# A change to a kernel

A Trainium2 kernel in raw Bass. Each change is traced through the code before it is run; then its result is given, and at the end why.

## The inputs

The reference program's inputs, by name, type and shape:

~~~text
x: float32 [8, 128, 256]
ctx_1024: float32 [8, 128, 128]
g_xattn: float32 [1]
g_ffn: float32 [1]
L0_xattn_Wq: float32 [256, 256]
L0_xattn_bq: float32 [256]
L0_xattn_Wk: float32 [128, 256]
L0_xattn_bk: float32 [256]
L0_xattn_Wv: float32 [128, 256]
L0_xattn_bv: float32 [256]
L0_xattn_Wkv_dca: float32 [128, 512]
L0_xattn_bkv_dca: float32 [512]
L0_xattn_qn_w: float32 [16]
L0_xattn_qn_b: float32 [16]
L0_xattn_kn_w: float32 [16]
L0_xattn_kn_b: float32 [16]
L0_xattn_kn_dca_w: float32 [16]
L0_xattn_kn_dca_b: float32 [16]
L0_xattn_Wo: float32 [256, 256]
L0_xattn_bo: float32 [256]
L0_ffn_W_up: float32 [1024, 256]
L0_ffn_b_up: float32 [1024]
L0_ffn_W_down: float32 [128, 1024]
L0_ffn_b_down: float32 [128]
L0_ffn_W_q: float32 [1024, 128]
L0_ffn_keys: float32 [8, 45, 2, 64]
L0_ffn_down_embed: float32 [2048, 128]
L0_ffn_up_embed: float32 [2048, 256]
~~~

## The kernel

This version passes the check below. Parts that the changes do not touch are left out, as marked.

~~~python
from contextlib import ExitStack
import concourse.bass as bass
from concourse import mybir
def gated_xattn_peer_kernel(
    nc: bass.Bass,
    x: bass.AP,
    x_t: bass.AP,
    y_t: bass.AP,
    gates: bass.AP,
    w_q: bass.AP,
    b_q: bass.AP,
    w_kv: bass.AP,
    b_kv: bass.AP,
    ln_wb: bass.AP,
    w_o: bass.AP,
    b_o: bass.AP,
    w_up_t: bass.AP,
    b_up: bass.AP,
    w_down_t: bass.AP,
    b_down: bass.AP,
    w_ret: bass.AP,
    keys_t: bass.AP,
# ... lines 23 to 26 left out
):
# ... lines 28 to 31 left out
    ALU = mybir.AluOpType
    ACT = mybir.ActivationFunctionType
    X = mybir.AxisListType.X
    P = 128
    B, S, D = x.shape
    DY, KEYS = y_t.shape[1:]
    DCA = 16
    MAIN = KEYS - DCA
    H, HD = 16, D // 16
    G = D // P
    HG = H // G
    DC = w_up_t.shape[1]
    NC = DC // P
    NK = keys_t.shape[2]
    NH, K = 8, 8
    HK = NH * K
    NE = 2048
    EC = NE // P
    PAIRS = P // 2
    QP = 16
    EPS_X, EPS_QK = 1e-5, 1e-6
    SCALE = HD ** -0.5
    ctx = ExitStack()
    with ctx:
        def sb(name, shape, dt=f32):
            return ctx.enter_context(nc.sbuf_tensor(name, shape, dt))
        def ps(name, shape, dt=f32):
            return ctx.enter_context(nc.psum_tensor(name, shape, dt))
        def sem(name):
            return ctx.enter_context(nc.semaphore(name))
# ... lines 62 to 64 left out
        side_mask = sb("side_mask", [P, 2])
# ... lines 66 to 71 left out
        bqkv = sb("bqkv", [P, 3 * D])
# ... lines 73 to 81 left out
        keys_sb = sb("keys_sb", [P, 8, NK])
        simw = sb("simw", [P, 2 * NH * NK])
        down_sb = sb("down_sb", [P, EC, P])
        up_sb = sb("up_sb", [P, EC, D])
# ... lines 86 to 90 left out
        def heads_area(i, h):
            return area[:, i * H * P:(i + 1) * H * P].rearrange("p (h c) -> p h c", h=h)
        def mask_area(i, a):
            return area[:, i * PAIRS * P // 2:(i + 1) * PAIRS * P // 2].bitcast(bf16).rearrange("p (a b) -> p a b", a=a)
# ... lines 95 to 98 left out
        SUM = HD
        o = 4 * H * P
        v_ext = area[:, o:o + B * H * 2 * (HD + 1)].rearrange("p (b h s d) -> p b h s d", b=B, h=H, s=2)
        o += B * H * 2 * (HD + 1)
        bv_side = area[:, o:o + 2 * D].rearrange("p (s n) -> p s n", s=2)
        o += 2 * D
        ctx_part = area[:, o:o + 2 * D].rearrange("p (h s d) -> p h s d", h=H, s=2)
        wq_sb = area2[:, 0:512].rearrange("p (g n) -> p g n", g=G)
# ... lines 107 to 113 left out
        wret_sb = area4[:, 0:1024].rearrange("p (c n) -> p c n", n=P)
# ... lines 115 to 177 left out
        bank = [ps(f"bank{i}", [P, 512]) for i in range(4)]
        wide = ps("wide", [P, 2048])
        bank += [wide[:, i * 512:(i + 1) * 512] for i in range(4)]
        bank = [b[:, :] for b in bank]
        made = {}
        def s(name):
            if name not in made:
                made[name] = ctx.enter_context(nc.semaphore(name))
            return made[name]
        def reuse(eng, name, count):
            if not isinstance(count, int) or count > 0:
                eng.wait_ge(s(name), count)
        def wait_apart(eng, name):
            eng.sem_inc(s(name), 1)
        class Chain:
            def __init__(self, eng, name):
                self.eng, self.sem, self.base, self.n = eng, s(name), 0, 0
            def link(self, ins, meanwhile=None):
                self.n += 1
                ins.then_inc(self.sem, 1)
                if meanwhile:
                    meanwhile()
                self.eng.wait_ge(self.sem, self.base + self.n)
        def steps(eng, body, ahead, chain=None, behind=0):
            for t in range(-ahead, 1 + behind):
                n0 = chain.n if chain else 0
                body(t)
            count = chain.n - n0 if chain else 0
            before = chain.base + chain.n if chain else 0
            with eng.Fori(1 + behind, B - ahead) as t:
                if chain:
                    chain.base, chain.n = t * count + (before - (1 + behind) * count), 0
                body(t)
                assert not chain or chain.n == count
            if chain:
                chain.base, chain.n = before + (B - ahead - 1 - behind) * count, 0
            for t in range(B - ahead, B + behind):
                body(t)
        def there(t):
            return not isinstance(t, int) or 0 <= t < B
        sides = ((0, 0, MAIN), (1, MAIN, KEYS))
        z_bank = (5, 6, 3, 4)
        pair_bank = (5, 6, 7, 5)
        block = ctx.enter_context(nc.Block())
        @block.sync
        def _(sp):
            def load_tile(t):
                reuse(sp, "v_ps", t)
                sp.dma_start(x_tile[:, :, :], x_t[bass.ds(t, 1)].rearrange("a p g n -> (a p) g n")).then_inc(s("tile_in"), 16)
                sp.dma_start(y_main[:, 0:MAIN], y_t[bass.ds(t, 1), :, 0:MAIN].rearrange("a p n -> (a p) n")).then_inc(s("tile_in"), 16)
                sp.dma_start(y_dca[:, MAIN:P], y_t[bass.ds(t, 1), :, MAIN:P].rearrange("a p n -> (a p) n")).then_inc(s("tile_in"), 16)
            sp.dma_start(wq_sb[:, :, :], w_q.rearrange("(g p) n -> p g n", p=P)).then_inc(s("wqkv_in"), 16)
            sp.dma_start(wkv_sb[:, :, :], w_kv.rearrange("a p n -> p a n")).then_inc(s("wqkv_in"), 16)
            sp.dma_start(bqkv[:, 0:D], b_q.unsqueeze(0).broadcast_to([P, D])).then_inc(s("wqkv_in"), 16)
            sp.dma_start(bqkv[0:MAIN, D:3 * D], b_kv[0:1, :].broadcast_to([MAIN, 2 * D])).then_inc(s("wqkv_in"), 16)
            sp.dma_start(bqkv[MAIN:P, D:3 * D], b_kv[1:2, :].broadcast_to([DCA, 2 * D])).then_inc(s("wqkv_in"), 16)
            sp.dma_start(x1[:, :, :], x.rearrange("b p n -> p b n")).then_inc(s("x_in"), 16)
            sp.wait_ge(s("y_zero"), 2)
            load_tile(0)
            sp.dma_start(gate_in[:, :], gates.unsqueeze(0).broadcast_to([P, 2])).then_inc(s("gate_in"), 16)
            sp.dma_start(bo_t[:, :], b_o.unsqueeze(0).broadcast_to([P, D])).then_inc(s("gate_in"), 16)
            sp.dma_start(wb[:, :], ln_wb).then_inc(s("wb_in"), 16)
            sp.dma_start(wo_sb[:, :, :], w_o.rearrange("(g p) n -> p g n", p=P)).then_inc(s("wo_in"), 16)
            sp.dma_start(wup_sb[:, :, :], w_up_t.rearrange("(g p) n -> p g n", p=P)).then_inc(s("ffn_in"), 16)
            sp.dma_start(bup_sb[:, :], b_up).then_inc(s("ffn_in"), 16)
            sp.dma_start(wdown_sb[:, :, :], w_down_t.rearrange("(c p) n -> p c n", p=P)).then_inc(s("ffn_in"), 16)
            sp.dma_start(bdown_sb[:, :], b_down).then_inc(s("ffn_in"), 16)
            sp.dma_start(wret_sb[:, :, :], w_ret.rearrange("(c p) n -> p c n", p=P)).then_inc(s("ret_in"), 16)
            sp.dma_start(keys_sb[:, :, :], keys_t).then_inc(s("ret_in"), 16)
            sp.dma_start(down_sb[:, :, :], down_t.rearrange("p (c r) -> p c r", r=P)).then_inc(s("ret_in"), 16)
            sp.dma_start(up_sb[:, :, :], up.rearrange("(c r) n -> r c n", r=P)).then_inc(s("ret_in"), 16)
            with sp.Fori(1, B) as t:
                load_tile(t)
            def spread_lo(t):
                row = lo_scratch[bass.ds(t, 1)]
                sp.wait_ge(s("lo_ready"), t + 1)
                for side in range(2):
                    sp.dma_start(row[:, :, side, :].rearrange("a j k -> (a j) k"),
                                 lo_bf[side * PAIRS:(side + 1) * PAIRS, :]).then_inc(s("lo_stored"), 16)
                sp.wait_ge(s("lo_stored"), (t + 1) * 32)
                reuse(sp, "pick_r_ready", t)
                sp.dma_start(lo_all[:, :, :].rearrange("p a b -> p (a b)"),
                             row.rearrange("a j s k -> a (j s k)").broadcast_to([P, PAIRS * P])).then_inc(s("lo_all_in"), 16)
            def store(t):
                sp.wait_ge(s("y_ready"), t + 1)
                sp.dma_start(out[bass.ds(t, 1)].rearrange("a p n -> (a p) n"), y_out[:, :]).then_inc(s("y_stored"), 16)
            def experts(t):
                if there(t + 2):
                    spread_lo(t + 2)
                if there(t):
                    store(t)
            steps(sp, experts, 2)
            sp.wait_ge(s("y_stored"), 16 * B)
# ... lines 271 to 294 left out
            pool.tensor_tensor(x1[:, :, :], x1[:, :, :], bo_t[:, :].unsqueeze(1).broadcast_to([P, B, D]), ALU.add).then_inc(s("x1_ready"), 1)
# ... lines 296 to 304 left out
            def rstd_x1(t):
                pool.wait_ge(s("var1_ready"), t + 1)
                reuse(pool, "xn1_ready", t)
                pool.tensor_tensor(rstd1[:, :], var1[:, :], minus_half[:, 0:1], ALU.pow).then_inc(s("rstd1_ready"), 1)
            def attention(t):
                if there(t - 1):
                    rstd_x1(t - 1)
                if there(t + 1):
                    diagonals(t + 1)
# ... lines 314 to 317 left out
        def _(act):
# ... lines 319 to 321 left out
            def squares(t):
                act.wait_ge(s("qk_ready"), t + 1)
                reuse(act, "qk_ss_ready", t)
                act.activation(qk_sq[:, :, :], qk[:, :, :], ACT.Square).then_inc(s("qk_sq_ready"), 1)
# ... lines 326 to 334 left out
            def exps(t):
                for g in range(G):
                    hs = slice(g * HG, (g + 1) * HG)
                    act.wait_ge(s("shifted_ready"), G * t + g + 1)
                    reuse(act, "prob_t_ps", G * t + (g + 1 - G))
                    act.activation(prob[:, hs, :], shifted[:, hs, :], ACT.Exp, scale=SCALE).then_inc(s("prob_ready"), 1)
# ... lines 341 to 347 left out
            def take_ctx(t):
                act.wait_ge(s("ctx_t_ps"), t + 1)
                reuse(act, "attn_ps", t)
                act.activation(ctx_t[:, :, :].rearrange("p g c -> p (g c)"), bank[3][:, 0:D], ACT.Copy).then_inc(s("ctx_t_ready"), 1)
            def take_xn1(t):
                act.wait_ge(s("xn1_t_ps"), t + 1)
                act.activation(xn1_t[:, :, bass.ds(t * P, P)], bank[3][:, 0:D].rearrange("p (g c) -> p g c", c=P),
                               ACT.Copy).then_inc(s("xn1_t_ready"), 1)
            def attention(t):
                if there(t):
                    exps(t)
# ... lines 359 to 362 left out
                if there(t):
                    take_prob(t)
                if there(t - 1):
                    take_xn1(t - 1)
                if there(t):
                    take_ctx(t)
            steps(act, attention, 2, behind=1)
            act.wait_ge(s("ffn_in"), 64)
            act.wait_ge(s("simw_ps"), 2)
            for side in range(2):
                for odd in range(2):
                    act.activation(simw[:, side * NH * NK:(side + 1) * NH * NK].rearrange("p (h o k) -> p h o k", o=2, k=NK)[:, :, odd, :],
                                   bank[3 + side + 2 * odd][:, 0:NH // 2 * NK].rearrange("p (h k) -> p h k", k=NK), ACT.Copy).then_inc(s("simw_ready"), 1)
            def silu_up(t, half):
                reuse(act, "down_ps", t)
                act.wait_ge(s("up_ps"), 2 * t + half + 1)
                for c in range(NC // 2):
                    i = half * NC // 2 + c
                    last = act.activation(h_t[:, i, :], bank[3 + half][:, c * P:(c + 1) * P], ACT.Silu, bias=bup_sb[:, i:i + 1])
                last.then_inc(s("h_t_ready"), 1)
            def take_hp(t):
                act.wait_ge(s("down_ps"), t + 1)
                act.activation(hp_t[:, bass.ds(t * P, P)], bank[2][:, 0:P], ACT.Identity, bias=bdown_sb[:, 0:1]).then_inc(s("hp_ready"), 1)
                reuse(act, "sim_ps", t)
                act.activation(hp[:, :], bank[2][:, 0:P], ACT.Identity, bias=bdown_sb[:, 0:1]).then_inc(s("hp_ready"), 1)
            def part_z(t, part, q):
                left = ("z_ps", "z_rest_ps", "z_low_ps")[part]
                if part == q == 0:
                    reuse(act, "z_sel_ps", 4 * t)
                act.wait_ge(s(left), 4 * t + q + 1)
                act.activation(z_part[:, part, :, 4 * q:4 * q + 4].rearrange("p t c -> p c t"),
                               bank[z_bank[q]].rearrange("p (c t) -> p c t", t=P),
                               ACT.Copy).then_inc(s(("z_top_ready", "z_mid_ready", "z_low_ready")[part]), 1)
            def exp_best(t):
                act.wait_ge(s("bshift_ready"), t + 1)
                reuse(act, "by_token_ready", t)
                act.activation(bexp[:, :, :], bshift[:, :, :], ACT.Exp).then_inc(s("bexp_ready"), 1)
# ... lines 400 to 408 left out
            def tanh_act(t):
                act.wait_ge(s("act_in_ready"), t + 1)
                reuse(act, "wt_hi_ready", t)
                act.activation(act_tanh[:, :], act_in[:, :], ACT.Tanh, scale=0.5).then_inc(s("act_tanh_ready"), 1)
# ... lines 413 to 421 left out
            def numbers(t):
                act.wait_ge(s("part_ready"), t + 1)
                reuse(act, "by_k_ps", t)
                act.activation(by_token[:, 0, :, :], part_u[:, 0:1, :].broadcast_to([P, 2, HK]), ACT.Copy)
                act.activation(by_token[:, 1, 0, :], part_u[:, 1, :], ACT.Copy)
                act.activation(by_token[:, 1, 1, :], part_u[:, 1, :], ACT.Copy, bias=float(EC)).then_inc(s("numbers_ready"), 1)
            def experts(t):
                if there(t + 2):
                    silu_up(t + 2, 0)
                if there(t):
                    tanh_act(t)
                if there(t + 2):
                    silu_up(t + 2, 1)
                if there(t + 1):
                    part_z(t + 1, 0, 0)
                    part_z(t + 1, 0, 1)
                if there(t + 2):
                    take_hp(t + 2)
                if there(t + 1):
                    for part, q in ((1, 0), (1, 1), (0, 2), (2, 0), (2, 1), (0, 3)):
                        part_z(t + 1, part, q)
                    take_by_k(t + 1)
                if there(t):
                    take_wt(t, 0)
                    take_wt(t, 1)
                if there(t + 1):
                    part_z(t + 1, 1, 2)
                    part_z(t + 1, 1, 3)
                if there(t):
                    take_wt(t, 2)
                    take_wt(t, 3)
                if there(t + 1):
                    part_z(t + 1, 2, 2)
                    part_z(t + 1, 2, 3)
                if there(t + 2):
                    exp_best(t + 2)
                    numbers(t + 2)
            steps(act, experts, 2)
        @block.vector
        def _(dve):
            chain = Chain(dve, "dve_step")
            link = chain.link
            dve.wait_ge(s("wqkv_in"), 80)
            tensors = [wq_sb[:, 0, :], wq_sb[:, 1, :], wkv_sb[:, 0, 0:D], wkv_sb[:, 1, 0:D], bqkv[:, 0:D], bqkv[:, D:2 * D]]
            tensors = [a.rearrange("p (h d) -> p h d", d=HD) for a in tensors]
            for i, a in enumerate(tensors):
                last = dve.tensor_reduce(means[:, i, :], a, X, ALU.add)
            link(last)
            link(dve.tensor_scalar(means[:, :, :], means[:, :, :], 1.0 / HD, None, ALU.mult))
            for i, a in enumerate(tensors):
                last = dve.tensor_tensor(a, a, means[:, i, :].unsqueeze(2).broadcast_to([P, H, HD]), ALU.subtract)
            last.then_inc(s("wqk_ready"), 1)
            dve.wait_ge(s("side_mask_ready"), 1)
            for side in range(2):
                dve.tensor_scalar(bv_side[:, side, :], bqkv[:, 2 * D:3 * D], side_mask[:, side:side + 1], None, ALU.mult)
            dve.tensor_copy(v_ext[:, :, :, :, SUM].rearrange("p b h s -> p (b h) s"), side_mask[:, :].unsqueeze(1).broadcast_to([P, B * H, 2]))
            dve.wait_ge(s("mean_ps"), 1)
            for g in range(G):
                last = dve.tensor_tensor(wq_sb[:, g, :], wq_sb[:, g, :], bank[0][:, 0:D], ALU.subtract)
            last.then_inc(s("wq_ready"), 1)
            dve.wait_ge(s("x_in"), 16)
            for t in range(B):
                last = dve.bn_stats(xstat[:, t, :], x1[:, t, :])
            link(last)
            for t in range(B):
                last = dve.bn_aggr(xmv[:, t, :], xstat[:, t, :])
            link(last)
            dve.tensor_scalar(xvar[:, :], xmv[:, :, 1], EPS_X, None, ALU.add).then_inc(s("xvar_ready"), 1)
            dve.wait_ge(s("gate_ready"), 1)
            dve.wait_ge(s("ident_ready"), 1)
            dve.tensor_scalar(minus_ident[:, :], ident[:, :], -1.0, None, ALU.mult).then_inc(s("minus_ident_ready"), 1)
            dve.tensor_scalar(half_gate[:, :], gate[:, 1:2], 0.5, None, ALU.mult)
            dve.tensor_scalar(bo_t[:, :], bo_t[:, :], gate[:, 0:1], None, ALU.mult).then_inc(s("bo_ready"), 1)
            def bias_qkv(t):
                dve.wait_ge(s("qk_ps"), t + 1)
# ... lines 497 to 518 left out
            def norm_qk(t):
                reuse(dve, "qk_t_ps", t)
                dve.tensor_tensor(qkn[:, :, :], qk[:, :, :], root[:, :].unsqueeze(2).broadcast_to([P, 2 * H, HD]),
                                  ALU.mult).then_inc(s("qkn_ready"), 1)
# ... lines 523 to 535 left out
            def take_context(t):
                pv = [bank[1 + g][:, 0:HG * 2 * (HD + 1)].rearrange("p (h s d) -> p h s d", h=HG, s=2) for g in range(G)]
                for g in range(G):
                    dve.wait_ge(s("pv_ps"), G * t + g + 1)
                    last = dve.reciprocal(rsum[:, g * HG:(g + 1) * HG, :], pv[g][:, :, :, SUM])
                link(last)
                for g in range(G):
                    hs = slice(g * HG, (g + 1) * HG)
                    reuse(dve, "ctx_ready", t)
                    last = dve.tensor_tensor(ctx_part[:, hs, :, :], pv[g][:, :, :, 0:HD],
                                             rsum[:, hs, :].unsqueeze(3).broadcast_to([P, HG, 2, HD]), ALU.mult)
                last.then_inc(s("pv_read"), 1)
                dve.wait_ge(s("pv_read"), t + 1)
                reuse(dve, "ctx_t_ps", t)
                dve.tensor_tensor(ctx_sb[:, :].rearrange("p (h d) -> p h d", d=HD), ctx_part[:, :, 0, :], ctx_part[:, :, 1, :],
                                  ALU.add).then_inc(s("ctx_ready"), 1)
            def residual(t):
                row = x1[:, bass.ds(t, 1), :]
                dve.wait_ge(s("attn_ps"), t + 1)
                dve.scalar_tensor_tensor(row, bank[0][:, 0:D].unsqueeze(1), gate[:, 0:1], row, ALU.mult, ALU.add).then_inc(s("x1_done"), 1)
                dve.wait_ge(s("x1_done"), t + 1)
                wait_apart(dve, "dve_passed")
                link(dve.bn_stats(stat1[:, :], row.rearrange("p a n -> p (a n)")))
                wait_apart(dve, "dve_passed")
                link(dve.bn_aggr(mv1[:, :], stat1[:, :]))
                reuse(dve, "rstd1_ready", t)
                dve.tensor_scalar(var1[:, :], mv1[:, 1:2], EPS_X, None, ALU.add).then_inc(s("var1_ready"), 1)
            def norm_x1(t):
                dve.wait_ge(s("rstd1_ready"), t + 1)
                reuse(dve, "xn1_t_ps", t)
                dve.tensor_scalar(xn1[:, :].unsqueeze(1), x1[:, bass.ds(t, 1), :], mv1[:, 0:1], rstd1[:, :], ALU.subtract, ALU.mult).then_inc(s("xn1_ready"), 1)
            def attention(t):
                if there(t):
                    softmax_shift(t)
# ... lines 570 to 575 left out
                if there(t + 2):
                    var_qk(t + 2)
                    norm_qk(t + 2)
                if there(t):
                    take_context(t)
            dve.wait_ge(s("xrstd_ready"), 1)
            dve.wait_ge(s("x1_ready"), 1)
            steps(dve, attention, 2, chain, behind=1)
            def top_keys(t):
                dve.wait_ge(s("sim_ps"), t + 1)
                wait_apart(dve, "dve_passed")
                sims = [bank[side][:, h * NK:(h + 1) * NK] for side in range(2) for h in range(NH)]
                for i, sim in enumerate(sims):
                    last = dve.max(top_v[:, i, :], sim)
                link(last)
                wait_apart(dve, "dve_passed")
                for i, sim in enumerate(sims):
                    last = dve.max_index(top_i[:, i, :], top_v[:, i, :], sim)
                last.then_inc(s("top_ready"), 1)
                dve.tensor_tensor(sums[:, :, :, :], top_v[:, 0:NH, :].unsqueeze(3).broadcast_to([P, NH, K, K]),
                                  top_v[:, NH:2 * NH, :].unsqueeze(2).broadcast_to([P, NH, K, K]), ALU.add)
                dve.wait_ge(s("top_ready"), t + 1)
                link(dve.tensor_copy(top_f[:, :, :], top_i[:, :, :].rearrange("p g a -> p a g")))
                wait_apart(dve, "dve_passed")
            def top_experts(t):
                for h in range(NH):
                    last = dve.max(best[:, h, :], sums[:, h, :, :].rearrange("p a b -> p (a b)"))
                link(last)
                dve.tensor_tensor(bshift[:, :, :], best[:, :, :], best[:, :, 0:1].broadcast_to([P, NH, K]), ALU.subtract).then_inc(s("bshift_ready"), 1)
                for h in range(NH):
                    last = dve.max_index(pick[:, h, :], best[:, h, :], sums[:, h, :, :].rearrange("p a b -> p (a b)"))
                link(last)
                flat = pick[:, :, :].rearrange("p h k -> p (h k)")
                dve.tensor_scalar(pick2[:, 0, :], flat, 3, None, ALU.logical_shift_right)
                link(dve.tensor_scalar(pick2[:, 1, :], flat, K - 1, None, ALU.bitwise_and))
                link(dve.tensor_copy(pick2f[:, :].rearrange("p (k s h) -> p k s h", s=2, h=NH), pick2[:, :, :].rearrange("p s (h k) -> p k s h", k=K)))
                link(dve.tensor_tensor(one_hot[:, :, :], iota8[:, :, :], pick2f[:, :].unsqueeze(1).broadcast_to([P, K, 2 * HK]), ALU.is_equal))
                def sum_exps():
                    dve.wait_ge(s("bexp_ready"), t + 1)
                    dve.tensor_reduce(bsum[:, :], bexp[:, :, :], X, ALU.add)
                def invert_sums():
                    dve.reciprocal(brec[:, :], bsum[:, :])
                def probabilities():
                    reuse(dve, "by_k_ps", t)
                    for side in range(2):
                        last = dve.tensor_tensor(by_token[:, 2, side, :].rearrange("p (h k) -> p h k", k=K), bexp[:, :, :],
                                                 brec[:, :].unsqueeze(2).broadcast_to([P, NH, K]), ALU.mult)
                    last.then_inc(s("by_token_ready"), 1)
                link(dve.tensor_tensor(chosen[:, :, :].rearrange("p a (k g) -> p a k g", k=K), one_hot[:, :, :].rearrange("p a (k g) -> p a k g", k=K),
                                       top_f[:, :, :].unsqueeze(2).broadcast_to([P, K, K, 2 * NH]), ALU.mult))
                sum_exps()
                link(dve.tensor_reduce(side_i[:, :, :, :].rearrange("p k s h -> p (k s h)"), chosen[:, :, :].rearrange("p a x -> p x a"), X, ALU.add))
                invert_sums()
                link(dve.scalar_tensor_tensor(expert_u[:, :].rearrange("p (h k) -> p k h", k=K), side_i[:, :, 0, :], float(NK), side_i[:, :, 1, :],
                                              ALU.mult, ALU.add))
                reuse(dve, "numbers_ready", t)
                dve.tensor_scalar(part_u[:, 0, :], expert_u[:, :], P - 1, None, ALU.bitwise_and)
                dve.tensor_scalar(part_u[:, 1, :], expert_u[:, :], 7, None, ALU.logical_shift_right).then_inc(s("part_ready"), 1)
                probabilities()
                dve.wait_ge(s("part_ready"), t + 1)
                reuse(dve, "lo_stored", 32 * t)
                dve.tensor_copy(lo_bf[:, :], part_u[:, 0, :]).then_inc(s("lo_ready"), 1)
            def mask_rows(t):
                dve.wait_ge(s("lo_all_in"), 16 * (t + 1))
                reuse(dve, "z_sel_ps", 4 * t)
                dve.tensor_scalar(pick_r[:, :, :], lo_all[:, :, :], iota_p[:, 0:1], None, ALU.is_equal).then_inc(s("pick_r_ready"), 1)
            def mask_hi(t):
                dve.wait_ge(s("by_k_ready"), 4 * (t + 1))
                reuse(dve, "wt_hi_ready", t)
                dve.tensor_tensor(pick_hi[:, :, :], lo_hi_k[:, 1:2, :].broadcast_to([P, 2 * EC, PAIRS]), iota_hi[:, :, :],
                                  ALU.is_equal).then_inc(s("pick_hi_ready"), 1)
            def mask_k(t, quarter):
                rows = slice(quarter * P // 4, (quarter + 1) * P // 4)
                reuse(dve, "wt_e_ps", 4 * t)
                last = dve.tensor_tensor(pick_k[:, rows, :], lo_hi_k[:, 0:1, :].broadcast_to([P, P // 4, PAIRS]), iota_lo[:, rows, :], ALU.is_equal)
                if quarter == 3:
                    last.then_inc(s("pick_k_ready"), 1)
            def select_z(t):
                dve.wait_ge(s("pick_hi_ready"), t + 1)
                for q in range(4):
                    dve.wait_ge(s("z_sel_ps"), 4 * t + q + 1)
                    for side in range(2):
                        rows = slice(side * PAIRS, (side + 1) * PAIRS)
                        last = dve.tensor_tensor(z_sel[rows, q * QP:(q + 1) * QP, :],
                                                 bank[pair_bank[q]].rearrange("p (j s c) -> p j s c", s=2, c=EC)[rows, :, side, :],
                                                 pick_hi[rows, side * EC:(side + 1) * EC, q * QP:(q + 1) * QP].rearrange("p c j -> p j c"), ALU.mult)
                    last.then_inc(s("z_sel_read"), 1)
                dve.wait_ge(s("z_sel_read"), 4 * (t + 1))
                link(dve.tensor_reduce(z_k[:, :], z_sel[:, :, :], X, ALU.add))
                dve.tensor_tensor(act_in[:, :], z_k[:, :], prob_k[:, :], ALU.mult).then_inc(s("act_in_ready"), 1)
            def weights(t, meanwhile):
                meanwhile(0)
                dve.wait_ge(s("act_tanh_ready"), t + 1)
                link(dve.scalar_tensor_tensor(wt[:, :], act_tanh[:, :], 1.0, act_in[:, :], ALU.add, ALU.mult), lambda: meanwhile(1))
                link(dve.tensor_copy(wt_part[:, 0, :], wt[:, :]))
                link(dve.tensor_tensor(wt_rest[:, :], wt[:, :], wt_part[:, 0, :], ALU.subtract), lambda: meanwhile(2))
                link(dve.tensor_copy(wt_part[:, 1, :], wt_rest[:, :]))
                reuse(dve, "wt_e_ps", 4 * t)
                link(dve.tensor_tensor(wt_part[:, 2, :], wt_rest[:, :], wt_part[:, 1, :], ALU.subtract), lambda: meanwhile(3))
                for part in range(3):
                    last = dve.tensor_tensor(wt_hi[:, part, :, :], pick_hi[:, :, :],
                                             wt_part[:, part:part + 1, :].broadcast_to([P, 2 * EC, PAIRS]), ALU.mult)
                last.then_inc(s("wt_hi_ready"), 1)
            def finish(t):
                dve.wait_ge(s("out_ps"), t + 1)
                reuse(dve, "y_stored", 16 * t)
                dve.scalar_tensor_tensor(y_out[:, :].unsqueeze(1), bank[2][:, 0:D].unsqueeze(1), half_gate[:, 0:1], x1[:, bass.ds(t, 1), :],
                                         ALU.mult, ALU.add).then_inc(s("y_ready"), 1)
            def experts(t):
                if there(t):
                    select_z(t)
                    weights(t, lambda i: mask_k(t, i))
                if there(t + 1):
                    mask_rows(t + 1)
                    mask_hi(t + 1)
                if there(t + 2):
                    top_keys(t + 2)
                    top_experts(t + 2)
                if there(t):
                    finish(t)
            dve.wait_ge(s("iota_ready"), 1)
            steps(dve, experts, 2, chain)
        @block.tensor
        def _(pe):
            mm = pe.matmul
            def transpose(to, what):
                return pe.transpose(to, what, ident[:, :])
            def qkv(t):
# ... lines 704 to 708 left out
                for i, (to, done) in enumerate(((bank[1][:, D:2 * D], "qk_ps"), (bank[2][:, 0:D], "v_ps"))):
                    cols = slice(i * D, (i + 1) * D)
                    mm(to, y_main[:, :], wkv_sb[:, 0, cols], start=True, stop=False)
                    mm(to, y_dca[:, :], wkv_sb[:, 1, cols], start=False, stop=True).then_inc(s(done), 1)
            def turn_qk(t):
                flat = qkn[:, :, :].rearrange("p h d -> p (h d)")
                pe.wait_ge(s("qkn_ready"), t + 1)
                reuse(pe, "ctx_t_ready", t - 1)
                reuse(pe, "k_t_ready", 2 * t)
                for i in range(2 * G):
                    last = transpose(bank[3][:, i * P:(i + 1) * P], flat[:, i * P:(i + 1) * P])
                last.then_inc(s("qk_t_ps"), 1)
            def scores(t):
                pe.wait_ge(s("q_t_ready"), t + 1)
                for g in range(G):
                    pe.wait_ge(s("k_diag_ready"), G * t + g + 1)
                    reuse(pe, "prob_t_ready", G * t + (g + 1 - G))
                    for half in range(2):
                        last = mm(bank[4 + 2 * g + half], q_t[:, g, :],
                                  k_diag[:, g, half * HG // 2:(half + 1) * HG // 2, :].rearrange("p h c -> p (h c)"), start=True, stop=True)
                    last.then_inc(s("scores_ready"), 1)
# ... lines 730 to 735 left out
            def context(t):
                pe.wait_ge(s("v_ready"), min(t + 3, B) if isinstance(t, int) else t + 3)
                for g in range(G):
                    pe.wait_ge(s("prob_t_ready"), G * t + g + 1)
# ... lines 740 to 743 left out
            def turn_ctx(t):
                pe.wait_ge(s("ctx_ready"), t + 1)
                pe.wait_ge(s("k_t_ready"), 2 * min(t + 2, B) if isinstance(t, int) else 2 * (t + 2))
                reuse(pe, "xn1_t_ready", t)
                for g in range(G):
                    last = transpose(bank[3][:, g * P:(g + 1) * P], ctx_sb[:, g * P:(g + 1) * P])
                last.then_inc(s("ctx_t_ps"), 1)
            def project(t):
                pe.wait_ge(s("ctx_t_ready"), t + 1)
                reuse(pe, "x1_done", t)
                for g in range(G):
                    last = mm(bank[0][:, 0:D], ctx_t[:, g, :], wo_sb[:, g, :], start=g == 0, stop=g == G - 1)
                last.then_inc(s("attn_ps"), 1)
            def turn_xn1(t):
                pe.wait_ge(s("xn1_ready"), t + 1)
                pe.wait_ge(s("k_t_ready"), 2 * min(t + 3, B) if isinstance(t, int) else 2 * (t + 3))
                pe.wait_ge(s("ctx_t_ready"), t + 1)
                for g in range(G):
                    last = transpose(bank[3][:, g * P:(g + 1) * P], xn1[:, g * P:(g + 1) * P])
                last.then_inc(s("xn1_t_ps"), 1)
            def attention(t):
                if there(t + 2):
                    qkv(t + 2)
# ... lines 767 to 779 left out
            pe.wait_ge(s("ident_ready"), 1)
            pe.wait_ge(s("wqk_ready"), 1)
            pe.wait_ge(s("mean_w_ready"), 1)
            for g in range(G):
                last = mm(bank[0][:, 0:D], mean_w[:, :], wq_sb[:, g, :], start=g == 0, stop=g == G - 1)
            last.then_inc(s("mean_ps"), 1)
            pe.wait_ge(s("wq_ready"), 1)
            pe.wait_ge(s("wo_in"), 16)
            steps(pe, attention, 2, behind=1)
            pe.wait_ge(s("ret_in"), 64)
            pe.wait_ge(s("xn1_t_ready"), B)
            for i in range(2 * NH):
                rows = slice(i % 2 * (P // 2), (i % 2 + 1) * (P // 2))
                h = i % NH // 2
                last = mm(bank[3 + i // NH + i % 2 * 2][:, h * NK:(h + 1) * NK], wret_sb[rows, i // 2, :], keys_sb[rows, i // 2, :], start=True, stop=True)
                if i >= 2 * NH - 2:
                    last.then_inc(s("simw_ps"), 1)
            pe.wait_ge(s("ffn_in"), 64)
            pe.wait_ge(s("simw_ready"), 4)
            pe.wait_ge(s("minus_ident_ready"), 1)
            def layer_up(t):
                reuse(pe, "z_low_ready", 4 * (t - 1))
                for half in range(2):
                    for c in range(NC // 2):
                        i = half * NC // 2 + c
                        for d in range(G):
                            last = mm(bank[3 + half][:, c * P:(c + 1) * P], wup_sb[:, d, i * P:(i + 1) * P], xn1_t[:, d, bass.ds(t * P, P)],
                                      start=d == 0, stop=d == G - 1)
                    last.then_inc(s("up_ps"), 1)
# ... lines 809 to 811 left out
                reuse(pe, "y_ready", t - 2)
                for c in range(NC):
                    last = mm(bank[2][:, 0:P], wdown_sb[:, c, :], h_t[:, c, :], start=c == 0, stop=c == NC - 1)
                last.then_inc(s("down_ps"), 1)
            def similarities(t):
                pe.wait_ge(s("hp_ready"), 2 * (t + 1))
                reuse(pe, "top_ready", t)
                for side in range(2):
                    last = mm(bank[side][:, 0:NH * NK], hp[:, :], simw[:, side * NH * NK:(side + 1) * NH * NK], start=True, stop=True)
                last.then_inc(s("sim_ps"), 1)
            def inner(t, q):
                if q == 0:
                    reuse(pe, "z_sel_read", 4 * t)
# ... lines 825 to 832 left out
            def take_off(t, part, q):
                pe.wait_ge(s(("z_top_ready", "z_mid_ready")[part]), 4 * t + q + 1)
                mm(bank[z_bank[q]].rearrange("p (c t) -> p c t", t=P), minus_ident[:, :], z_part[:, part, :, 4 * q:4 * q + 4].rearrange("p t c -> p c t"),
                   start=False, stop=True, skip_group_check=True).then_inc(s(("z_rest_ps", "z_low_ps")[part]), 1)
# ... lines 837 to 844 left out
            def gather(t):
                pe.wait_ge(s("pick_r_ready"), t + 1)
                pe.wait_ge(s("z_low_ready"), 4 * (t + 1))
                reuse(pe, "wt_e_ready", 8 * t)
                for q in range(4):
                    if q == 3:
                        pe.wait_ge(s("z_sel_read"), 4 * t + 1)
                    for j in range(QP):
                        pair = q * QP + j
                        for part in range(3):
                            last = mm(bank[pair_bank[q]][:, j * 2 * EC:(j + 1) * 2 * EC].rearrange("p (s c) -> p s c", c=EC), pick_r[:, pair, :],
                                      z_part[:, part, :, :].rearrange("p (s j) c -> p s j c", s=2)[:, :, pair, :], start=part == 0, stop=part == 2)
                    last.then_inc(s("z_sel_ps"), 1)
# ... lines 858 to 867 left out
                    for part in range(3):
                        last = mm(bank[pair_bank[q]][:, j * 2 * EC:(j + 1) * 2 * EC], pick_k[:, :, pair], wt_hi[:, part, :, pair],
                                  start=part == 0, stop=part == 2)
                last.then_inc(s("wt_e_ps"), 1)
            def combine(t):
                pe.wait_ge(s("wt_e_ready"), 8 * (t + 1))
                pe.wait_ge(s("by_k_ready"), 4 * min(t + 2, B) if isinstance(t, int) else 4 * (t + 2))
                for c in range(EC):
                    last = mm(bank[2][:, 0:D], wt_e[:, c, :], up_sb[:, c, :], start=c == 0, stop=c == EC - 1)
                last.then_inc(s("out_ps"), 1)
            def experts(t):
                if there(t + 2):
                    layer_up(t + 2)
                if there(t + 1):
                    inner(t + 1, 0)
                    inner(t + 1, 1)
                if there(t + 2):
                    layer_down(t + 2)
                if there(t + 1):
                    take_off(t + 1, 0, 0)
                    take_off(t + 1, 0, 1)
                    inner(t + 1, 2)
                if there(t + 2):
                    similarities(t + 2)
                if there(t + 1):
                    take_off(t + 1, 1, 0)
                    take_off(t + 1, 1, 1)
                    inner(t + 1, 3)
                    turn_by_token(t + 1)
                if there(t):
                    scatter(t, 0)
                    scatter(t, 1)
                if there(t + 1):
                    take_off(t + 1, 0, 2)
                    take_off(t + 1, 0, 3)
                if there(t):
                    scatter(t, 2)
                    scatter(t, 3)
                if there(t + 1):
                    take_off(t + 1, 1, 2)
                    take_off(t + 1, 1, 3)
                if there(t):
                    combine(t)
                if there(t + 1):
                    gather(t + 1)
            steps(pe, experts, 2)
def kernel(**inputs):
    import numpy as np
    import concourse.bacc as bacc
    from concourse import mybir as _mybir
    from concourse.bass_utils import run_bass_kernel_spmd
    a = {k.removeprefix("L0_"): np.asarray(v) for k, v in inputs.items()}
    D, H, HD, P, DCA = 256, 16, 16, 128, 16
    def heads_apart(w):
        return w.reshape(*w.shape[:-1], H, 2, HD).swapaxes(-3, -2).reshape(*w.shape[:-1], 2 * D)
    xn = [a["xattn_qn_w"], a["xattn_qn_b"], a["xattn_kn_w"], a["xattn_kn_b"], a["xattn_kn_dca_w"], a["xattn_kn_dca_b"]]
    keys = a["ffn_keys"].transpose(2, 0, 3, 1)
    keys = keys.reshape(8, P, keys.shape[3]).transpose(1, 0, 2)
    laid = {
        "x": a["x"],
        "x_t": a["x"].reshape(8, P, D // P, P).transpose(0, 3, 2, 1),
        "y_t": a["ctx_1024"].swapaxes(1, 2),
        "gates": np.concatenate([a["g_xattn"], a["g_ffn"]]),
        "w_q": a["xattn_Wq"],
        "b_q": a["xattn_bq"],
        "w_kv": np.stack([heads_apart(np.concatenate([a["xattn_Wk"], a["xattn_Wv"]], 1)), a["xattn_Wkv_dca"]]),
        "b_kv": np.stack([heads_apart(np.concatenate([a["xattn_bk"], a["xattn_bv"]])), a["xattn_bkv_dca"]]),
        "ln_wb": np.stack([np.tile(v, P // HD) for v in xn], 1),
        "w_o": a["xattn_Wo"],
        "b_o": a["xattn_bo"],
        "w_up_t": a["ffn_W_up"].T,
        "b_up": a["ffn_b_up"].reshape(-1, P).T,
        "w_down_t": a["ffn_W_down"].T,
        "b_down": a["ffn_b_down"].reshape(P, 1),
        "w_ret": a["ffn_W_q"],
        "keys_t": keys,
        "down_t": a["ffn_down_embed"].T,
        "up": a["ffn_up_embed"],
    }
    nc = bacc.Bacc("TRN2", target_bir_lowering=False, num_devices=1)
    arrays, args = {}, []
    for name, v in laid.items():
        v = np.ascontiguousarray(v)
        arrays[name] = v
        args.append(nc.dram_tensor(name, v.shape, _mybir.dt.from_np(v.dtype), kind="ExternalInput").ap())
    scratch = nc.dram_tensor("lo_scratch", (8, 64, 2, 64), _mybir.dt.bfloat16, kind="Internal").ap()
    out = nc.dram_tensor("out", (8, P, D), _mybir.dt.float32, kind="ExternalOutput").ap()
    gated_xattn_peer_kernel(nc, *args, scratch, out)
    r = run_bass_kernel_spmd(nc, [arrays], core_ids=[0])
    return r.results[0]["out"]
~~~

## The check

Each version is built for the chip and then run in the instruction-level simulator with its race detector on. The run must end, and the outputs must be finite and agree with the reference within bounds. A version can fail by a data race, a semaphore race, a deadlock, NaN or inf, wrong values, a read of memory that it has not written, or a refusal by the build. The simulator fills memory that was never written with NaN and refuses most reads of bytes that still belong to an earlier tile.

## Change 1, to the kernel above

~~~diff
--- before.py
+++ after.py
@@ -198,21 +198,27 @@
                 if meanwhile:
                     meanwhile()
                 self.eng.wait_ge(self.sem, self.base + self.n)
-        def steps(eng, body, ahead, chain=None, behind=0):
-            for t in range(-ahead, 1 + behind):
+        def steps(eng, body, ahead, chain=None, behind=0, first=None, before={}):
+            def step(t):
+                if t in before:
+                    before[t]()
                 n0 = chain.n if chain else 0
                 body(t)
-            count = chain.n - n0 if chain else 0
-            before = chain.base + chain.n if chain else 0
+                return chain.n - n0 if chain else 0
+            for t in range(-ahead if first is None else first, 1 + behind):
+                count = step(t)
+            done = chain.base + chain.n if chain else 0
             with eng.Fori(1 + behind, B - ahead) as t:
                 if chain:
-                    chain.base, chain.n = t * count + (before - (1 + behind) * count), 0
+                    chain.base, chain.n = t * count + (done - (1 + behind) * count), 0
                 body(t)
                 assert not chain or chain.n == count
             if chain:
-                chain.base, chain.n = before + (B - ahead - 1 - behind) * count, 0
+                chain.base, chain.n = done + (B - ahead - 1 - behind) * count, 0
             for t in range(B - ahead, B + behind):
-                body(t)
+                step(t)
+        def at(t, *which):
+            return isinstance(t, int) and t in which
         def there(t):
             return not isinstance(t, int) or 0 <= t < B
         sides = ((0, 0, MAIN), (1, MAIN, KEYS))
@@ -237,16 +243,20 @@
             sp.dma_start(gate_in[:, :], gates.unsqueeze(0).broadcast_to([P, 2])).then_inc(s("gate_in"), 16)
             sp.dma_start(bo_t[:, :], b_o.unsqueeze(0).broadcast_to([P, D])).then_inc(s("gate_in"), 16)
             sp.dma_start(wb[:, :], ln_wb).then_inc(s("wb_in"), 16)
+            sp.dma_start(wret_sb[:, :, :], w_ret.rearrange("(c p) n -> p c n", p=P)).then_inc(s("ret_in"), 16)
+            sp.dma_start(keys_sb[:, :, :], keys_t).then_inc(s("ret_in"), 16)
+            load_tile(1)
             sp.dma_start(wo_sb[:, :, :], w_o.rearrange("(g p) n -> p g n", p=P)).then_inc(s("wo_in"), 16)
+            load_tile(2)
             sp.dma_start(wup_sb[:, :, :], w_up_t.rearrange("(g p) n -> p g n", p=P)).then_inc(s("ffn_in"), 16)
             sp.dma_start(bup_sb[:, :], b_up).then_inc(s("ffn_in"), 16)
             sp.dma_start(wdown_sb[:, :, :], w_down_t.rearrange("(c p) n -> p c n", p=P)).then_inc(s("ffn_in"), 16)
             sp.dma_start(bdown_sb[:, :], b_down).then_inc(s("ffn_in"), 16)
-            sp.dma_start(wret_sb[:, :, :], w_ret.rearrange("(c p) n -> p c n", p=P)).then_inc(s("ret_in"), 16)
-            sp.dma_start(keys_sb[:, :, :], keys_t).then_inc(s("ret_in"), 16)
-            sp.dma_start(down_sb[:, :, :], down_t.rearrange("p (c r) -> p c r", r=P)).then_inc(s("ret_in"), 16)
-            sp.dma_start(up_sb[:, :, :], up.rearrange("(c r) n -> r c n", r=P)).then_inc(s("ret_in"), 16)
-            with sp.Fori(1, B) as t:
+            load_tile(3)
+            sp.dma_start(down_sb[:, :, :], down_t.rearrange("p (c r) -> p c r", r=P)).then_inc(s("experts_in"), 16)
+            load_tile(4)
+            sp.dma_start(up_sb[:, :, :], up.rearrange("(c r) n -> r c n", r=P)).then_inc(s("experts_in"), 16)
+            with sp.Fori(5, B) as t:
                 load_tile(t)
             def spread_lo(t):
                 row = lo_scratch[bass.ds(t, 1)]
@@ -366,14 +376,15 @@
                     take_xn1(t - 1)
                 if there(t):
                     take_ctx(t)
-            steps(act, attention, 2, behind=1)
-            act.wait_ge(s("ffn_in"), 64)
-            act.wait_ge(s("simw_ps"), 2)
-            for side in range(2):
-                for odd in range(2):
-                    act.activation(simw[:, side * NH * NK:(side + 1) * NH * NK].rearrange("p (h o k) -> p h o k", o=2, k=NK)[:, :, odd, :],
-                                   bank[3 + side + 2 * odd][:, 0:NH // 2 * NK].rearrange("p (h k) -> p h k", k=NK), ACT.Copy).then_inc(s("simw_ready"), 1)
+            def take_simw():
+                act.wait_ge(s("simw_ps"), 2)
+                for side in range(2):
+                    for odd in range(2):
+                        act.activation(simw[:, side * NH * NK:(side + 1) * NH * NK].rearrange("p (h o k) -> p h o k", o=2, k=NK)[:, :, odd, :],
+                                       bank[3 + side + 2 * odd][:, 0:NH // 2 * NK].rearrange("p (h k) -> p h k", k=NK), ACT.Copy).then_inc(s("simw_ready"), 1)
             def silu_up(t, half):
+                if half == 0 and at(t, 0):
+                    act.wait_ge(s("ffn_in"), 64)
                 reuse(act, "down_ps", t)
                 act.wait_ge(s("up_ps"), 2 * t + half + 1)
                 for c in range(NC // 2):
@@ -437,6 +448,9 @@
                     part_z(t + 1, 0, 1)
                 if there(t + 2):
                     take_hp(t + 2)
+                if at(t, -1):
+                    exp_best(0)
+                    numbers(0)
                 if there(t + 1):
                     for part, q in ((1, 0), (1, 1), (0, 2), (2, 0), (2, 1), (0, 3)):
                         part_z(t + 1, part, q)
@@ -453,10 +467,11 @@
                 if there(t + 1):
                     part_z(t + 1, 2, 2)
                     part_z(t + 1, 2, 3)
-                if there(t + 2):
+                if there(t + 2) and not at(t, -2):
                     exp_best(t + 2)
                     numbers(t + 2)
-            steps(act, experts, 2)
+            steps(act, attention, 2, behind=1, before={-1: take_simw, B: lambda: experts(-2)})
+            steps(act, experts, 2, first=-1)
         @block.vector
         def _(dve):
             chain = Chain(dve, "dve_step")
@@ -471,14 +486,6 @@
             for i, a in enumerate(tensors):
                 last = dve.tensor_tensor(a, a, means[:, i, :].unsqueeze(2).broadcast_to([P, H, HD]), ALU.subtract)
             last.then_inc(s("wqk_ready"), 1)
-            dve.wait_ge(s("side_mask_ready"), 1)
-            for side in range(2):
-                dve.tensor_scalar(bv_side[:, side, :], bqkv[:, 2 * D:3 * D], side_mask[:, side:side + 1], None, ALU.mult)
-            dve.tensor_copy(v_ext[:, :, :, :, SUM].rearrange("p b h s -> p (b h) s"), side_mask[:, :].unsqueeze(1).broadcast_to([P, B * H, 2]))
-            dve.wait_ge(s("mean_ps"), 1)
-            for g in range(G):
-                last = dve.tensor_tensor(wq_sb[:, g, :], wq_sb[:, g, :], bank[0][:, 0:D], ALU.subtract)
-            last.then_inc(s("wq_ready"), 1)
             dve.wait_ge(s("x_in"), 16)
             for t in range(B):
                 last = dve.bn_stats(xstat[:, t, :], x1[:, t, :])
@@ -487,6 +494,14 @@
                 last = dve.bn_aggr(xmv[:, t, :], xstat[:, t, :])
             link(last)
             dve.tensor_scalar(xvar[:, :], xmv[:, :, 1], EPS_X, None, ALU.add).then_inc(s("xvar_ready"), 1)
+            dve.wait_ge(s("mean_ps"), 1)
+            for g in range(G):
+                last = dve.tensor_tensor(wq_sb[:, g, :], wq_sb[:, g, :], bank[0][:, 0:D], ALU.subtract)
+            last.then_inc(s("wq_ready"), 1)
+            dve.wait_ge(s("side_mask_ready"), 1)
+            for side in range(2):
+                dve.tensor_scalar(bv_side[:, side, :], bqkv[:, 2 * D:3 * D], side_mask[:, side:side + 1], None, ALU.mult)
+            link(dve.tensor_copy(v_ext[:, :, :, :, SUM].rearrange("p b h s -> p (b h) s"), side_mask[:, :].unsqueeze(1).broadcast_to([P, B * H, 2])))
             dve.wait_ge(s("gate_ready"), 1)
             dve.wait_ge(s("ident_ready"), 1)
             dve.tensor_scalar(minus_ident[:, :], ident[:, :], -1.0, None, ALU.mult).then_inc(s("minus_ident_ready"), 1)
@@ -551,6 +566,8 @@
                                   ALU.add).then_inc(s("ctx_ready"), 1)
             def residual(t):
                 row = x1[:, bass.ds(t, 1), :]
+                if at(t, 0):
+                    dve.wait_ge(s("x1_ready"), 1)
                 dve.wait_ge(s("attn_ps"), t + 1)
                 dve.scalar_tensor_tensor(row, bank[0][:, 0:D].unsqueeze(1), gate[:, 0:1], row, ALU.mult, ALU.add).then_inc(s("x1_done"), 1)
                 dve.wait_ge(s("x1_done"), t + 1)
@@ -579,7 +596,6 @@
                 if there(t):
                     take_context(t)
             dve.wait_ge(s("xrstd_ready"), 1)
-            dve.wait_ge(s("x1_ready"), 1)
             steps(dve, attention, 2, chain, behind=1)
             def top_keys(t):
                 dve.wait_ge(s("sim_ps"), t + 1)
@@ -685,14 +701,20 @@
                 if there(t):
                     select_z(t)
                     weights(t, lambda i: mask_k(t, i))
-                if there(t + 1):
+                if there(t + 1) and not at(t, -1):
                     mask_rows(t + 1)
                     mask_hi(t + 1)
                 if there(t + 2):
                     top_keys(t + 2)
                     top_experts(t + 2)
-                if there(t):
+                if at(t, -1):
+                    mask_rows(0)
+                    mask_hi(0)
+                if at(t, B - 1):
+                    finish(t - 1)
+                if there(t) and not at(t, B - 2):
                     finish(t)
+            dve.wait_ge(s("xn1_t_ps"), B)
             dve.wait_ge(s("iota_ready"), 1)
             steps(dve, experts, 2, chain)
         @block.tensor
@@ -749,6 +771,8 @@
                     last = transpose(bank[3][:, g * P:(g + 1) * P], ctx_sb[:, g * P:(g + 1) * P])
                 last.then_inc(s("ctx_t_ps"), 1)
             def project(t):
+                if at(t, 0):
+                    pe.wait_ge(s("wo_in"), 16)
                 pe.wait_ge(s("ctx_t_ready"), t + 1)
                 reuse(pe, "x1_done", t)
                 for g in range(G):
@@ -783,21 +807,18 @@
             for g in range(G):
                 last = mm(bank[0][:, 0:D], mean_w[:, :], wq_sb[:, g, :], start=g == 0, stop=g == G - 1)
             last.then_inc(s("mean_ps"), 1)
-            pe.wait_ge(s("wq_ready"), 1)
-            pe.wait_ge(s("wo_in"), 16)
-            steps(pe, attention, 2, behind=1)
-            pe.wait_ge(s("ret_in"), 64)
-            pe.wait_ge(s("xn1_t_ready"), B)
-            for i in range(2 * NH):
-                rows = slice(i % 2 * (P // 2), (i % 2 + 1) * (P // 2))
-                h = i % NH // 2
-                last = mm(bank[3 + i // NH + i % 2 * 2][:, h * NK:(h + 1) * NK], wret_sb[rows, i // 2, :], keys_sb[rows, i // 2, :], start=True, stop=True)
-                if i >= 2 * NH - 2:
-                    last.then_inc(s("simw_ps"), 1)
-            pe.wait_ge(s("ffn_in"), 64)
-            pe.wait_ge(s("simw_ready"), 4)
-            pe.wait_ge(s("minus_ident_ready"), 1)
+            def fold_keys():
+                pe.wait_ge(s("ret_in"), 32)
+                for i in range(2 * NH):
+                    rows = slice(i % 2 * (P // 2), (i % 2 + 1) * (P // 2))
+                    h = i % NH // 2
+                    last = mm(bank[3 + i // NH + i % 2 * 2][:, h * NK:(h + 1) * NK], wret_sb[rows, i // 2, :], keys_sb[rows, i // 2, :], start=True, stop=True)
+                    if i >= 2 * NH - 2:
+                        last.then_inc(s("simw_ps"), 1)
             def layer_up(t):
+                if at(t, 0):
+                    pe.wait_ge(s("ffn_in"), 64)
+                    pe.wait_ge(s("xn1_t_ready"), 1)
                 reuse(pe, "z_low_ready", 4 * (t - 1))
                 for half in range(2):
                     for c in range(NC // 2):
@@ -815,6 +836,8 @@
                 last.then_inc(s("down_ps"), 1)
             def similarities(t):
                 pe.wait_ge(s("hp_ready"), 2 * (t + 1))
+                if at(t, 0):
+                    pe.wait_ge(s("simw_ready"), 4)
                 reuse(pe, "top_ready", t)
                 for side in range(2):
                     last = mm(bank[side][:, 0:NH * NK], hp[:, :], simw[:, side * NH * NK:(side + 1) * NH * NK], start=True, stop=True)
@@ -871,6 +894,7 @@
                 last.then_inc(s("wt_e_ps"), 1)
             def combine(t):
                 pe.wait_ge(s("wt_e_ready"), 8 * (t + 1))
+                reuse(pe, "y_ready", t)
                 pe.wait_ge(s("by_k_ready"), 4 * min(t + 2, B) if isinstance(t, int) else 4 * (t + 2))
                 for c in range(EC):
                     last = mm(bank[2][:, 0:D], wt_e[:, c, :], up_sb[:, c, :], start=c == 0, stop=c == EC - 1)
@@ -906,11 +930,18 @@
                 if there(t + 1):
                     take_off(t + 1, 1, 2)
                     take_off(t + 1, 1, 3)
-                if there(t):
+                if there(t) and there(t + 2):
                     combine(t)
                 if there(t + 1):
                     gather(t + 1)
-            steps(pe, experts, 2)
+                if there(t) and not there(t + 2):
+                    combine(t)
+            pe.wait_ge(s("wq_ready"), 1)
+            steps(pe, attention, 2, behind=1, before={-1: fold_keys, B: lambda: experts(-2)})
+            pe.wait_ge(s("experts_in"), 32)
+            pe.wait_ge(s("xn1_t_ready"), B)
+            pe.wait_ge(s("minus_ident_ready"), 1)
+            steps(pe, experts, 2, first=-1)
 def kernel(**inputs):
     import numpy as np
     import concourse.bacc as bacc
~~~

### Trace

1. Hunks, in order:
- `steps` gains `first` and `before` hooks, with `before` renamed to `done` inside; `at` is added.
- SP: the wret and keys loads move up, `load_tile(1..4)` is interleaved with the weights, down/up now signal `experts_in`, and the Fori starts at 5.
- ACT: `take_simw` becomes a hook before step -1, and `experts(-2)` becomes a hook before step B. The `ffn_in` wait moves into `silu_up`, and `exp_best(0)`/`numbers(0)` run at t=-1.
- DVE: the setup is reordered, with one extra `link`. `x1_ready` is awaited in `residual(0)`. Masks for tile 0 come after `top_experts(1)`, `finish(6)` moves to step 7, and `xn1_t_ps >= B` is awaited before experts.
- PE: `wo_in` is awaited in `project(0)`. `fold_keys` (banks 3-6) runs before step -1, and `experts(-2)` before step B. Waits move into `layer_up(0)` and `similarities(0)`. `combine` gains `reuse(pe, "y_ready", t)` and is placed after `gather` at the tail.

2. Loop counts. Attention has `ahead=2, behind=1`: t = -2..1, Fori 2..5 (`range(1 + behind, B - ahead)` is 2 to 5), then 6, 7, 8. Experts with `first=-1`: -1, 0, Fori 1..5, then 6, 7. `before` keys are integers and are tested only in `step`; B=8 is reached in the tail. For DVE, experts keeps `first=None`, so t=-2 stays there. `count` is the last prologue step's count, and the assert holds since the code guarded by `at` makes no `link` call.

3. Does the SP queue deadlock? `load_tile(1)` waits `v_ps >= 1`, from `qkv(0)` at PE step -2. Its inputs (`wqkv_in`, tile 0, x) are issued earlier. `fold_keys` needs `ret_in >= 32`; both loads stand before `load_tile(1)`. `load_tile(2)` needs `qkv(1)` at step -1, after the fold. `wo_in` sits behind `load_tile(1)` only and is needed at step 0. `load_tile(3)` and `load_tile(4)` need `qkv(2)` and `qkv(3)`, at steps 0 and 1. No cycle appears. The `ret_in` total is now exactly 32 and `experts_in` 32, so full counts are awaited.

4. DVE setup. `wq_ready` comes after the x statistics; PE waits `wq_ready` only after `mean_ps`, so no cycle. `xvar_ready` no longer follows the mean. `x1_ready` covers the Pool add into `x1`; `residual(0)` is called at an integer step, because the prologue reaches 1, and `at(t, 0)` therefore fires before its first x1 access.

5. Where does `turn_qk(0)` run? The PE attention call list is partly left out, but printed waits bound it. `turn_ctx(t)` waits `k_t_ready >= 2*(t+2)`, so tile t+1 must already be turned in step t. `turn_qk(t+2)` in step t would wait for `ctx_t_ready >= t+1`, which is produced only after `turn_ctx(t)`, reached later. So `turn_qk(t+1)` belongs to step t, and tile 0 to step -1, just after the fold.

6. Is bank 3 protected between the fold and `turn_qk(0)`? The fold writes bank `3 + i // NH + i % 2 * 2`: banks 3 and 5 for i<8, 4 and 6 after. ACT reads `bank[3 + side + 2 * odd]` in `take_simw`, bank 3 first. `turn_qk(0)` writes `bank[3][:, i * P:(i + 1) * P]` for four blocks, the whole bank. Its waits are `qkn_ready >= 1`, `reuse(pe, "ctx_t_ready", -1)` (none) and `reuse(pe, "k_t_ready", 0)` (none). None is `simw_ready`.

7. Could `qkn_ready >= 1` imply `take_simw` indirectly? `norm_qk(0)` is in DVE step -2. It needs ACT `squares(0)`. If those squares stood in ACT step -1, then in general DVE step t would wait for ACT step t+1 before `take_context(t)`, while ACT step t waits in `take_ctx(t)`: a cycle in the passing kernel. So `squares(0)` is in ACT step -2, ahead of `take_simw`. The signal precedes the bank 3 read and orders nothing after it. `qkv(1)` lies between the fold and the transpose; its first lines are left out, but its natural inputs are tile 1 and readers of tile 0. The old code had `simw_ready >= 4` before PE reused these banks; that wait now stands only in `similarities(0)`. The PE transpose and the ACT read are unordered, and the Trainium skill's PSUM page says a TensorE write with a ScalarE read on one bank and quadrant collides with no hardware arbitration.

8. Banks 4-6 after the fold: `scores(0)` waits `q_t_ready`. Its producer is left out; no claim is made.

9. The other hook: PE `experts(-2)` before attention step 8. It runs `layer_up(0)`, `layer_down(0)`, `similarities(0)`. Bank 3: `project(7)` awaited `ctx_t_ready >= 8`, so the earlier context read is over. Bank 2: the softmax context reads precede `ctx_ready`, hence `turn_ctx(7)`. `xn1_t` tile 0 is covered by `xn1_t_ready >= 1`. These close.

10. Bank 0 in the same hook: `project(7)` writes `bank[0][:, 0:D]`, and DVE `residual(7)` reads it, raising `x1_done` to 8. `similarities(0)` then writes `bank[0][:, 0:NH * NK]` after `hp_ready >= 2`, `simw_ready >= 4` and `top_ready` with count 0. Does anything there need `x1_done >= 8`? `hp_ready` comes from ACT `take_hp(0)`, fed by `down_ps` and `up_ps`. The ACT hook also stands before `take_xn1(7)`. The printed links never reach `residual(7)`; part of `layer_down` is left out. Formerly `xn1_t_ready >= B` before all experts ordered this pair; it now comes after the hook. This is a second unordered pair, PE write against DVE read and also an overwrite of attention output.

11. Tail. DVE step 6 skips finish; PE step 6 does `gather(7)` then `combine(6)`. DVE step 7 runs `finish(6)` on `out_ps >= 7`, raising `y_ready` to 7, and `combine(7)` waits `y_ready >= 7`. No cycle, and bank 2 is protected. At t=-1, ACT `exp_best(0)` follows `take_hp(1)`; DVE needs it for `top_experts(0)` at step -2, and PE supplies `hp` work without needing masks of tile 0 until `gather(0)`.

12. Weighing: no stall found. Two hazards follow from moved waits, bank 3 at step -1 and bank 0 at step 8. The first is met early and rests on fully printed `turn_qk` waits, with only a left-out line of `qkv` or of the call list able to close it. A race report on bank 3 is the forecast.

Verdict before the run: it fails with a data race (chance of passing: 10 in 100).

### Result

The version failed with a data race.

~~~text
PsumBankConflict: PSUM bank conflict (core 0): PE WRITE(bank3) and the earlier Activation READ(bank3) both use PSUM bank 3, partitions 0-31, and nothing orders them: the earlier instruction is Activation instruction #3 and engine PE is only synchronized with Activation instructions through #2.
Prior Instruction I-267 : ACT Activation wait:S[simw_ps]>=2 out=[dt.float32@simw_set:[[720, 128], [90, 4], [1, 45]]] in=[dt.float32@bank3_set:[[512, 128], [1, 180]], 0, 1, 0] func=ActivationFunctionType.Copy  update:S[simw_ready]++1
Current Instruction I-1892 :  PE Matmult wait:S[qkn_ready]>=1 out=[dt.float32@bank3_set:[[512, 128], [1, 128]]] in=[dt.float32@ident_set:[[128, 128], [1, 128]], dt.float32@area2_set+3072:[[4096, 128], [1, 128]]] start_tensor_calc=True stop_tensor_calc=True is_transpose=True tile_size=(128, 128) tile_position=(0, 0) 
~~~

## Trying a fix

Trace step 6 found it: I-267, Activation #3, is `take_simw` reading bank 3; I-1892 is `turn_qk(0)`, whose `qkn_ready` >= 1 reaches only Activation #2. `turn_qk(0)` must wait `simw_ready` >= 4. Step 10's bank 0 slip is mended by moving `similarities(0)` behind `xn1_t_ready` >= B.

~~~diff
--- before.py
+++ after.py
@@ -736,4 +736,6 @@
                 flat = qkn[:, :, :].rearrange("p h d -> p (h d)")
                 pe.wait_ge(s("qkn_ready"), t + 1)
+                if at(t, 0):
+                    pe.wait_ge(s("simw_ready"), 4)
                 reuse(pe, "ctx_t_ready", t - 1)
                 reuse(pe, "k_t_ready", 2 * t)
@@ -912,5 +914,5 @@
                     take_off(t + 1, 0, 1)
                     inner(t + 1, 2)
-                if there(t + 2):
+                if there(t + 2) and not at(t, -2):
                     similarities(t + 2)
                 if there(t + 1):
@@ -941,4 +943,5 @@
             pe.wait_ge(s("experts_in"), 32)
             pe.wait_ge(s("xn1_t_ready"), B)
+            similarities(0)
             pe.wait_ge(s("minus_ident_ready"), 1)
             steps(pe, experts, 2, first=-1)
~~~

Four `simw_ready` increments cover all reads of banks 3 to 6, and ACT needs only the fold before giving them. `xn1_t_ready` >= B puts `similarities(0)` after `residual(7)`; ACT's early `take_hp(0)` needs no `sim_ps`, and DVE still gets the count before `top_keys(0)`. The remaining risk is storage shared through left-out lines: the early hook writes `h_t` and `hp` while attention step 8 is still due. That keeps the odds short of certain. Chance of passing: 77 in 100.

The patched version passed the check.

The run confirms the patch as a whole, in the simulator and not on a chip. It cures the reported fault: `turn_qk(0)` now starts after all four copies, and PE's queue carries that order to whatever it issues later. The copies need more than the fold, against what the try says: ACT's queue also runs its step -2 before `take_simw`. The passing run met no deadlock there. The bank 3 hunk was not run without the bank 0 hunk, so no run here shows step 10's pair to be a fault. The patch gives up the overlap of `similarities(0)` with attention step 8. The `simw_ready` wait in `similarities(0)` is now redundant.

## Why change 1 failed

The deciding rule is the checker's: a PE write and an ACT read of one bank and quadrant must be ordered. The PSUM page of the Trainium skill gives the chip the same hazard: no arbitration, an error status and wrong reads if they overlap. An early transpose would also replace key products before they are copied. Before the change, attention was over when the fold ran, and PE's `simw_ready` >= 4 stood ahead of every expert matmul.

The trace in hindsight. Step 6 decided it, by listing the waits of `turn_qk(0)` against the bank 3 read; step 7 added why `qkn_ready` cannot cover that read.

Step 5 inferred the place of `turn_qk` from printed waits, and the message agrees that it follows the fold's read. Step 7 leaned on left-out lines of the call lists and of `qkv`; the message settles that nothing in them orders the read.

Step 10's pair, bank 0 between `residual(7)` and `similarities(0)`, was not reached by the failing run. The patched version orders it through `xn1_t_ready` >= B, since `norm_x1(7)` needs the `rstd1_ready` that follows `residual(7)`. Step 8 stays open for the failing version; in the patched one the wait in `turn_qk(0)` covers the copies from banks 4 to 6 for later PE writes. Step 9 did not examine bank 4, which `layer_up` also writes, and its reading of `project(7)` rests on the left-out PE call list.

To carry over. When one-time PSUM work moves from between two phases into a pipeline, list each bank it uses and find what orders the next access by another engine to the same bank and quadrant after the last one: a wait on a semaphore that the last access, or a later compute instruction or drain of its engine, increments, a chain of waits that starts from such an increment, or a draining barrier. A wait left further down, or a `reuse` with count 0, orders nothing there.
